# Finishing the last row group in two column halves: multiply, add, transpose, normalise and store

A Trainium2 kernel in raw Bass, reviewed for correctness before it was run.

## The reference

~~~python
import numpy as np
import jax
import jax.numpy as jnp
def _softmax(x, axis=-1):
    return jax.nn.softmax(x, axis=axis)
def _gelu(x):
    return jax.nn.gelu(x, approximate=True)
def _silu(x):
    return jax.nn.silu(x)
def _sigmoid(x):
    return jax.nn.sigmoid(x)
def _layernorm(x, axis=-1, eps=1e-05):
    m = jnp.mean(x, axis=axis, keepdims=True)
    v = jnp.var(x, axis=axis, keepdims=True)
    return (x - m) / jnp.sqrt(v + eps)
def _scatter_add(tgt, idx, src, axis=0):
    return tgt.at[idx].add(src)
def _segment_sum(src, seg, n):
    return jax.ops.segment_sum(src, seg, n)
kernel_name = 'mk_adj_resnorm_d1_adj_r2_6f2131'
def setup_inputs(seed: int=0):
    np.random.seed(seed)
    _w = jnp.asarray
    def _rec_inputs():
        import jax
        import jax.numpy as jnp
        _gk = jax.random.key(seed)
        x = 0.5 + 0.2887 * jax.random.normal(jax.random.fold_in(_gk, 1), (4096, 256), jnp.float32)
        _a = jax.random.bernoulli(jax.random.fold_in(_gk, 2), 0.00195312, (4096, 4096))
        _a = jnp.logical_or(_a, jnp.eye(4096, dtype=bool))
        _af = _a.astype(jnp.float32)
        _af = _af * jax.random.uniform(jax.random.fold_in(_gk, 3), (4096, 4096), jnp.float32, 0.05, 1)
        adj = _af
        return (x, adj)
    x, adj = _rec_inputs()
    def _L0_gnn_setup():
        import jax, jax.numpy as jnp
        import numpy as np
        N = 4096
        IN_C = 256
        OUT_C = 256
        key = jax.random.key(seed)
        k1, k2, k3 = jax.random.split(key, 3)
        adj_matrix = jax.random.uniform(k1, (N, N), dtype=jnp.float32)
        x = jax.random.uniform(k2, (N, IN_C), dtype=jnp.float32)
        weight = jax.random.uniform(k3, (IN_C, OUT_C), dtype=jnp.float32) / 4 - 0.125
        return {'x': x, 'adj_matrix': adj_matrix, 'weight': weight}
    _L0_gnn_all = _L0_gnn_setup()
    _L0_gnn_in = {k: v for k, v in _L0_gnn_all.items() if k in ('weight',)}
    del _L0_gnn_all
    return {'x': x, 'adj': adj, 'L0_gnn_weight': _L0_gnn_in['weight']}
def reference(x, adj, L0_gnn_weight):
    import jax
    import jax.numpy as jnp
    def _L0_gnn_ref(x, adj_matrix, weight):
        import jax, jax.numpy as jnp
        import numpy as np
        N = 4096
        IN_C = 256
        OUT_C = 256
        n = adj_matrix.shape[0]
        deg = jnp.sum(adj_matrix, axis=1)
        dinv = (deg + 1.0) ** (-0.5)
        aug = dinv[:, None] * (adj_matrix + jnp.eye(n, dtype=adj_matrix.dtype)) * dinv[None, :]
        return jax.nn.relu(aug @ x @ weight)
    x = _layernorm(x + _L0_gnn_ref(x, adj, L0_gnn_weight), axis=-1)
    return x
_drawn_inputs = setup_inputs
def setup_inputs(seed=0):
    import zlib
    import numpy as np
    out = dict(_drawn_inputs(seed))
    spreads = {}
    factors = {}
    for name, (base, spread) in spreads.items():
        noise = np.random.default_rng([zlib.crc32(name.encode()), seed]).standard_normal(out[name].shape)
        drawn = base * np.exp(spread * noise) if base else spread * noise
        out[name] = jnp.asarray(drawn.astype(out[name].dtype))
    for name, factor in factors.items():
        out[name] = (out[name] * factor).astype(out[name].dtype)
    return out
~~~

## The kernel before

This version passed the check below.

~~~python
import concourse.bass as bass
from concourse import mybir
from contextlib import ExitStack
P = 128
N = 4096
C = 256
CT = C // P
R = 512
T = R // P
B = N // R
BLK = T * R
HALF = BLK // 2
EPS = 1e-5
RAW_SLOTS = 4
SPLIT_SLOTS = 2
NAT_SLOTS = 3
XT_SLOTS = 2
X_SLOTS = 5
EARLY = 3
def low(k):
    return max(k + 1, 2)
def start(k):
    return sum(low(r) for r in range(k))
def upper(k):
    return sum(B - low(r) for r in range(k))
STREAM1 = [(0, 0), (1, 0), (2, 0), (0, 1), (1, 1), (2, 1), (3, 0), (2, 2),
           (3, 1), (3, 2), (4, 0), (3, 3), (4, 1), (4, 2), (4, 3), (5, 0), (4, 4)]
STREAM1 += [(k, j) for k in range(B) for j in range(low(k)) if (k, j) not in STREAM1]
AHEAD = [3, 7, 11, 16]
def place(k, j):
    return STREAM1.index((k, j))
BY_VECTOR = [1, 3, 5, upper(1) + 1, upper(1) + 3, upper(1) + 5, upper(2) + 4]
PHASE1 = start(B)
TOTAL = B * B
ORDER = [3, 6, 2, 5, 1, 4, 0]
def schedule():
    rows = [(k, [(place(k, j), j) for j in range(low(k))]) for k in range(B)]
    n = PHASE1
    for k in ORDER:
        rows.append((k, [(n + i, low(k) + i) for i in range(B - low(k))]))
        n += B - low(k)
    return rows
def nat_turns(k):
    left, slots = B - 1 - k, k - 1 if k > EARLY else k + 1
    turns = [left // slots + (i < left % slots) for i in range(slots)]
    return turns + [0] * (k + 1 - slots)
def build(nc, at, nat, xt, w, x, out):
    f32 = mybir.dt.float32
    f32r = mybir.dt.float32r
    ALU = mybir.AluOpType
    ACT = mybir.ActivationFunctionType
    AX = mybir.AxisListType
    ctx = ExitStack()
    with ctx:
        def sb(name, shape, dt=f32):
            return ctx.enter_context(nc.sbuf_tensor(name, shape, dt))
        def bank(name):
            return ctx.enter_context(nc.psum_tensor(name, [P, 512], f32))
        def sem(name):
            return ctx.enter_context(nc.semaphore(name))
        raw = sb("raw", [P, RAW_SLOTS * BLK])
        hi = sb("hi", [P, SPLIT_SLOTS * BLK], f32r)
        lo = sb("lo", [P, SPLIT_SLOTS * BLK], f32r)
        hi_f = hi[:, :].bitcast(f32)
        natx = sb("natx", [P, NAT_SLOTS * BLK])
        y = sb("y", [P, N // P, 2, C], f32r)
        y_f = y[:, :, :, :].bitcast(f32)
        xw = sb("xw", [P, N // P, C])
        colsum = sb("colsum", [P, BLK])
        folded = sb("folded", [P, R])
        xts = sb("xts", [P, XT_SLOTS, CT, R])
        ws = sb("ws", [P, CT, C])
        ones = sb("ones", [P, 1])
        ident = sb("ident", [P, P])
        natsum = sb("natsum", [P, B, T, B])
        natdeg = sb("natdeg", [P, T])
        deg = sb("deg", [P, T])
        root = sb("root", [P, 2, T])
        inv = sb("inv", [P, T])
        tmp = sb("tmp", [P, T])
        dinv = sb("dinv", [P, N // P])
        stats = sb("stats", [P, 2, T, 6])
        moments = sb("moments", [P, 2, T, 2])
        var = sb("var", [P, 2, T])
        rstd = sb("rstd", [P, T])
        zmain = [[bank(f"z{s}{c}") for c in range(CT)] for s in range(2)]
        side = [bank(f"side{h}") for h in range(2)]
        deg_bank = bank("degsum")
        w_loaded = sem("w_loaded")
        xt_loaded = [sem(f"xt_loaded{s}") for s in range(XT_SLOTS)]
        raw_loaded = [sem(f"raw_loaded{s}") for s in range(RAW_SLOTS)]
        nat_loaded = [sem(f"nat_loaded{s}") for s in range(NAT_SLOTS)]
        x_loaded = [sem(f"x_loaded{s}") for s in range(X_SLOTS)]
        stored = [sem(f"stored{s}") for s in range(X_SLOTS)]
        raw_ready = sem("raw_ready")
        ident_zero = sem("ident_zero")
        ident_ready = sem("ident_ready")
        consts = sem("consts")
        xw_done = sem("xw_done")
        xw_copied = sem("xw_copied")
        diag_ready = sem("diag_ready")
        hi_ready = sem("hi_ready")
        lo_ready = sem("lo_ready")
        halves_used = sem("halves_used")
        summed = sem("summed")
        fold_done = sem("fold_done")
        nat_summed = sem("nat_summed")
        nat_summed_v = sem("nat_summed_v")
        deg_summed = sem("deg_summed")
        var_ready = sem("var_ready")
        root_ready = sem("root_ready")
        dinv_ready = sem("dinv_ready")
        yhi_ready = sem("yhi_ready")
        y_ready = sem("y_ready")
        z_copied = sem("z_copied")
        z_added = sem("z_added")
        turned = sem("turned")
        relu_done = sem("relu_done")
        normed = sem("normed")
        step = sem("step")
        DIAG = [place(k, k) for k in range(B)]
        ROWS = schedule()
        FINISH = [B - 1] + ORDER
        LAST = [ROWS[B - 1 + e][1][-1][0] for e in range(B)]
        SUMMED = {place(k, j): start(k) - k + max(j, 1) for k in range(B) for j in range(low(k))}
        def raw_at(n, a=0, size=BLK):
            return raw[:, bass.ds((n % RAW_SLOTS) * BLK + a, size)]
        def split_at(tensor, n, a=0, size=BLK):
            return tensor[:, bass.ds((n % SPLIT_SLOTS) * BLK + a, size)]
        def zbanks(g):
            return side if g == 2 else zmain[g % 2]
        def zt(k):
            return xw[:, k * T:(k + 1) * T, :].rearrange("p t c -> p (t c)").rearrange(
                "p (c r) -> p c r", c=CT)
        def xslot(e):
            s = e % X_SLOTS
            return natx[:, s * T * C:(s + 1) * T * C].rearrange("p (t c) -> p t c", c=C)
        def relu_slot(e):
            return xts[:, e % XT_SLOTS, :, :].rearrange("p c r -> p (c r)").rearrange(
                "p (t c) -> p t c", c=C)
        def sweep(eng, start, stop, body):
            if stop - start >= 3:
                with eng.Fori(start, stop) as n:
                    body(n)
            else:
                for n in range(start, stop):
                    body(n)
        block = ctx.enter_context(nc.Block())
        @block.sync
        def _(sp):
            sp.dma_start(ws[:, :, :], w).then_inc(w_loaded, 16)
            def load_xt(b):
                if b >= XT_SLOTS:
                    sp.wait_ge(xw_done, 2 * (b - XT_SLOTS) + 2)
                sp.dma_start(xts[:, b % XT_SLOTS, :, :], xt[b]).then_inc(xt_loaded[b % XT_SLOTS], 16)
            def load_raw(n):
                if n >= RAW_SLOTS:
                    sp.wait_ge(lo_ready, 2 * (n - RAW_SLOTS) + 2)
                    if n - RAW_SLOTS <= DIAG[4]:
                        sp.wait_ge(summed, SUMMED[n - RAW_SLOTS])
                sp.dma_start(raw_at(n), at[n]).then_inc(raw_loaded[n % RAW_SLOTS], 16)
            def load_nat(m):
                if m >= NAT_SLOTS:
                    former = m - NAT_SLOTS
                    vector = sum(v <= former for v in BY_VECTOR)
                    if former in BY_VECTOR:
                        sp.wait_ge(nat_summed_v, vector)
                    else:
                        sp.wait_ge(nat_summed, former - vector + 1)
                s = m % NAT_SLOTS
                sp.dma_start(natx[:, s * BLK:(s + 1) * BLK], nat[m]).then_inc(nat_loaded[s], 16)
            def load_nats(k, first, stop):
                for i in range(first, stop):
                    load_nat(upper(k) + i)
            load_xt(0)
            load_xt(1)
            load_raw(0)
            load_raw(3)
            for i in range(B - low(0)):
                load_nat(i)
                if i + 2 < B - 2:
                    load_xt(i + 2)
            load_raw(1)
            load_xt(6)
            load_raw(2)
            load_xt(7)
            load_raw(4)
            load_nats(1, 0, 6)
            load_raw(5)
            load_nats(2, 0, 3)
            load_raw(7)
            load_raw(6)
            load_nats(2, 3, 5)
            load_raw(8)
            load_nats(3, 0, 1)
            load_raw(9)
            load_nats(3, 1, 2)
            load_raw(11)
            load_nats(3, 2, 3)
            load_raw(10)
            load_nats(3, 3, 4)
            load_raw(12)
            load_nats(4, 0, 1)
            load_raw(13)
            load_nats(4, 1, 2)
            load_raw(14)
            load_nats(4, 2, 3)
            load_raw(16)
            load_raw(15)
            for k in range(5, B):
                i = 0
                for j, turns in enumerate(nat_turns(k)):
                    if place(k, j) > DIAG[4]:
                        load_raw(place(k, j))
                    load_nats(k, i, i + turns)
                    i += turns
            sp.wait_ge(nat_summed, upper(B) - len(BY_VECTOR))
            def load_x(e):
                if e >= X_SLOTS:
                    sp.wait_ge(stored[e % X_SLOTS], 16 * (e // X_SLOTS))
                sp.dma_start(xslot(e), x[FINISH[e]]).then_inc(x_loaded[e % X_SLOTS], 16)
            def store(e):
                sp.wait_ge(normed, T * (e + 1))
                sp.dma_start(out[FINISH[e]], xslot(e)).then_inc(stored[e % X_SLOTS], 16)
            for e in range(X_SLOTS):
                load_x(e)
            n = PHASE1
            for e in range(B):
                stop = min(TOTAL, LAST[e] + RAW_SLOTS + 5)
                for i in range(n, stop):
                    load_raw(i)
                n = max(n, stop)
                store(e)
                if e + X_SLOTS < B:
                    load_x(e + X_SLOTS)
            for s in range(X_SLOTS):
                sp.wait_ge(stored[s], 16 * len(range(s, B, X_SLOTS)))
        @block.gpsimd
        def _(pool):
            nc.gpsimd.memset(ident[:, :], 0.0).then_inc(ident_zero, 1)
            pool.wait_ge(ident_zero, 1)
            nc.gpsimd.affine_select(out=ident[:, :], in_=ident[:, :], compare_op=ALU.not_equal, fill=1.0,
                                    base=0, pattern=[[-1, P]], channel_multiplier=1).then_inc(ident_ready, 1)
            with pool.Fori(0, TOTAL // RAW_SLOTS) as i:
                for s in range(RAW_SLOTS):
                    pool.wait_ge(raw_loaded[s], 16 * (i + 1))
                    pool.sem_inc(raw_ready, 1)
        @block.scalar
        def _(act):
            def round_hi(n):
                act.wait_ge(raw_ready, n + 1)
                for h in range(2):
                    if not isinstance(n, int) or n >= SPLIT_SLOTS:
                        act.wait_ge(halves_used, 2 * (n - SPLIT_SLOTS) + h + 1)
                    nc.scalar.activation(split_at(hi, n, h * HALF, HALF), raw_at(n, h * HALF, HALF),
                                         ACT.Copy).then_inc(hi_ready, 1)
            def round_diag(k):
                act.wait_ge(diag_ready, k + 1)
                round_hi(DIAG[k])
            def sum_nat(k, i):
                m = upper(k) + i
                s = m % NAT_SLOTS
                act.wait_ge(nat_loaded[s], 16 * (m // NAT_SLOTS + 1))
                if m == 0:
                    act.wait_ge(consts, 1)
                for t in range(T):
                    a = natx[:, s * BLK + t * R:s * BLK + (t + 1) * R]
                    last = nc.scalar.activation(a, a, ACT.Copy, accum_out=natsum[:, k, t, i:i + 1])
                last.then_inc(nat_summed, 1)
            def copy_xw(b):
                for h in range(2):
                    act.wait_ge(xw_done, 2 * b + h + 1)
                    nc.scalar.activation(xw[:, b * T + 2 * h:b * T + 2 * h + 2, :], side[h][:, :],
                                         ACT.Copy).then_inc(xw_copied, 1)
            def take_root(i, src):
                act.wait_ge(var_ready, i + 1)
                nc.scalar.activation(root[:, i % 2, :], src, ACT.Sqrt).then_inc(root_ready, 1)
            def hi_of_y(k):
                act.wait_ge(dinv_ready, k + 1)
                for t in range(k * T, (k + 1) * T):
                    nc.scalar.activation(y[:, t, 0, :], xw[:, t, :], ACT.Copy,
                                         scale=dinv[:, t:t + 1]).then_inc(yhi_ready, 1)
            def round_y(k):
                take_root(k, deg[:, :])
                hi_of_y(k)
            def copy_z(k):
                act.wait_ge(halves_used, 2 * place(k, low(k) - 1) + 2)
                act.wait_ge(y_ready, k + 1)
                for c in range(CT):
                    last = nc.scalar.activation(zt(k)[:, c, :], zbanks(k)[c][:, :], ACT.Copy)
                last.then_inc(z_copied, 1)
            def relu(e):
                k = FINISH[e]
                if e >= XT_SLOTS:
                    act.wait_ge(var_ready, B + e - XT_SLOTS + 1)
                for t in range(T):
                    act.wait_ge(turned, T * e + t // 2 * 2 + 2)
                    nc.scalar.activation(relu_slot(e)[:, t, :], side[t // 2][:, t % 2 * C:(t % 2 + 1) * C],
                                         ACT.Relu, scale=dinv[:, k * T + t:k * T + t + 1]).then_inc(relu_done, 1)
            act.wait_ge(consts, 1)
            nc.scalar.activation(root[:, 0, 0:1], ones[:, :], ACT.Sqrt)
            copy_xw(0)
            copy_xw(1)
            sum_nat(0, 0)
            copy_xw(2)
            round_diag(0)
            copy_xw(3)
            sum_nat(0, 2)
            copy_xw(4)
            sum_nat(0, 4)
            copy_xw(5)
            round_y(0)
            round_hi(1)
            sum_nat(1, 0)
            copy_xw(6)
            round_hi(2)
            sum_nat(1, 2)
            copy_xw(7)
            sum_nat(1, 4)
            round_hi(3)
            round_y(1)
            round_diag(1)
            sum_nat(2, 0)
            sum_nat(2, 1)
            round_hi(5)
            copy_z(0)
            round_hi(6)
            copy_z(1)
            sum_nat(2, 2)
            sum_nat(2, 3)
            round_diag(2)
            round_y(2)
            sum_nat(3, 0)
            round_hi(8)
            sum_nat(3, 1)
            round_hi(9)
            copy_z(2)
            sum_nat(3, 2)
            round_hi(10)
            sum_nat(3, 3)
            round_y(3)
            round_diag(3)
            sum_nat(4, 0)
            round_hi(12)
            round_hi(13)
            copy_z(3)
            sum_nat(4, 1)
            round_hi(14)
            sum_nat(4, 2)
            round_hi(15)
            round_y(4)
            round_diag(4)
            for k in range(5, B):
                n0 = start(k)
                i = 0
                first = 0
                for j, turns in enumerate(nat_turns(k)[:k]):
                    if turns or j < 2:
                        if place(k, j) > DIAG[4]:
                            round_hi(place(k, j))
                        first = j + 1
                    if j == 1:
                        copy_z(k - 1)
                    for _ in range(turns):
                        sum_nat(k, i)
                        i += 1
                sweep(act, n0 + first, n0 + k, round_hi)
                round_y(k)
                round_diag(k)
            n = PHASE1
            for busy in sorted({PHASE1, *(n + 2 for n in LAST), *(n + 4 for n in LAST)}):
                sweep(act, n, min(busy + 1, TOTAL), round_hi)
                n = busy + 1
                if busy == PHASE1:
                    copy_z(B - 1)
                for e in range(B):
                    if busy == LAST[e] + 4:
                        take_root(B + e, var[:, e % 2, :])
                    if busy == LAST[e] + 2:
                        relu(e)
        @block.vector
        def _(dve):
            chain = [0]
            def link(instruction):
                chain[0] += 1
                instruction.then_inc(step, 1)
                dve.wait_ge(step, chain[0])
            nc.vector.memset(ones[:, :], 1.0)
            nc.vector.memset(natsum[:, :, :, :], 0.0).then_inc(consts, 1)
            def wait_block(n):
                if isinstance(n, int) and n in AHEAD:
                    dve.wait_ge(raw_loaded[n % RAW_SLOTS], 16 * (n // RAW_SLOTS + 1))
                else:
                    dve.wait_ge(raw_ready, n + 1)
            def add_identity(k):
                n = DIAG[k]
                wait_block(n)
                if k == 0:
                    dve.wait_ge(ident_ready, 1)
                s = n % RAW_SLOTS * BLK
                a = raw[:, s:s + (T - 1) * (R + P)].rearrange("p (u c) -> p u c", u=T - 1)[:, :, 0:P]
                b = raw[:, s + (T - 1) * (R + P):s + BLK]
                nc.vector.tensor_tensor(a, a, ident[:, :].unsqueeze(1).broadcast_to([P, T - 1, P]), ALU.add)
                nc.vector.tensor_tensor(b, b, ident[:, :], ALU.add).then_inc(diag_ready, 1)
                dve.wait_ge(diag_ready, k + 1)
            def sum_first(k):
                if k < 2:
                    add_identity(k)
                if k:
                    dve.wait_ge(fold_done, k)
                wait_block(place(k, 1))
                nc.vector.tensor_tensor(colsum[:, :], raw_at(place(k, 0)), raw_at(place(k, 1)),
                                        ALU.add).then_inc(summed, 1)
            def sum_next(n, former):
                wait_block(n)
                dve.wait_ge(summed, former)
                nc.vector.tensor_tensor(colsum[:, :], colsum[:, :], raw_at(n), ALU.add).then_inc(summed, 1)
            def sum_nat(k, i):
                m = upper(k) + i
                s = m % NAT_SLOTS
                dve.wait_ge(nat_loaded[s], 16 * (m // NAT_SLOTS + 1))
                nc.vector.tensor_reduce(natsum[:, k, :, i],
                                        natx[:, s * BLK:(s + 1) * BLK].rearrange("p (t r) -> p t r", t=T),
                                        AX.X, ALU.add).then_inc(nat_summed_v, 1)
            def fold(k):
                dve.wait_ge(summed, SUMMED[place(k, low(k) - 1)])
                link(nc.vector.tensor_tensor(colsum[:, 0:HALF], colsum[:, 0:HALF], colsum[:, HALF:BLK], ALU.add))
                if k:
                    dve.wait_ge(deg_summed, k)
                nc.vector.tensor_tensor(folded[:, :], colsum[:, 0:R], colsum[:, R:2 * R],
                                        ALU.add).then_inc(fold_done, 1)
            def take_half(n, h):
                dve.wait_ge(hi_ready, 2 * n + h + 1)
                nc.vector.tensor_tensor(split_at(lo, n, h * HALF, HALF), raw_at(n, h * HALF, HALF),
                                        split_at(hi_f, n, h * HALF, HALF), ALU.subtract).then_inc(lo_ready, 1)
            def take_lo(n):
                take_half(n, 0)
                take_half(n, 1)
            def refine(i, d, result):
                dve.wait_ge(root_ready, i + 1)
                dve.wait_ge(var_ready, i + 1)
                link(nc.vector.reciprocal(inv[:, :], root[:, i % 2, :]))
                link(nc.vector.scalar_tensor_tensor(out=tmp[:, :], in0=inv[:, :], scalar=-0.5, in1=inv[:, :],
                                                    op0=ALU.mult, op1=ALU.mult))
                link(nc.vector.tensor_tensor(tmp[:, :], tmp[:, :], d, ALU.mult))
                return nc.vector.scalar_tensor_tensor(out=result, in0=tmp[:, :], scalar=1.5, in1=inv[:, :],
                                                      op0=ALU.add, op1=ALU.mult)
            def scale_factors(k):
                dve.wait_ge(nat_summed, upper(k + 1) - sum(v < upper(k + 1) for v in BY_VECTOR))
                if k < EARLY:
                    dve.wait_ge(nat_summed_v, sum(v < upper(k + 1) for v in BY_VECTOR))
                link(nc.vector.tensor_reduce(natdeg[:, :], natsum[:, k, :, :], AX.X, ALU.add))
                dve.wait_ge(deg_summed, k + 1)
                nc.vector.tensor_tensor(deg[:, :], deg_bank[:, 0:T], natdeg[:, :], ALU.add).then_inc(var_ready, 1)
                refine(k, deg[:, :], dinv[:, k * T:(k + 1) * T]).then_inc(dinv_ready, 1)
            def lo_of_y(k):
                dve.wait_ge(dinv_ready, k + 1)
                for t in range(k * T, (k + 1) * T):
                    dve.wait_ge(yhi_ready, t + 1)
                    last = nc.vector.scalar_tensor_tensor(out=y[:, t, 1, :], in0=xw[:, t, :],
                                                          scalar=dinv[:, t:t + 1], in1=y_f[:, t, 0, :],
                                                          op0=ALU.mult, op1=ALU.subtract)
                last.then_inc(y_ready, 1)
            def add_z(e):
                g = B - 1 + e
                a = zt(FINISH[e])
                dve.wait_ge(halves_used, 2 * LAST[e] + 2)
                dve.wait_ge(z_copied, FINISH[e] + 1)
                for c in range(CT):
                    last = nc.vector.tensor_tensor(a[:, c, :], a[:, c, :], zbanks(g)[c][:, :], ALU.add)
                last.then_inc(z_added, 1)
            def residual(e, tiles):
                xe = xslot(e)
                dve.wait_ge(x_loaded[e % X_SLOTS], 16 * (e // X_SLOTS + 1))
                for t in tiles:
                    dve.wait_ge(relu_done, T * e + t + 1)
                    last = nc.vector.tensor_tensor(xe[:, t, :], xe[:, t, :], relu_slot(e)[:, t, :], ALU.add)
                link(last)
                for t in tiles:
                    last = nc.vector.bn_stats(stats[:, e % 2, t, :], xe[:, t, :])
                link(last)
                for t in tiles:
                    last = nc.vector.bn_aggr(moments[:, e % 2, t, :], stats[:, e % 2, t, :])
                link(last)
                if T - 1 in tiles:
                    nc.vector.tensor_scalar(var[:, e % 2, :], moments[:, e % 2, :, 1], EPS, None, ALU.add).then_inc(var_ready, 1)
            def normalise(e):
                xe = xslot(e)
                link(refine(B + e, var[:, e % 2, :], rstd[:, :]))
                for t in range(T):
                    nc.vector.tensor_scalar(xe[:, t, :], xe[:, t, :], moments[:, e % 2, t, 0:1], rstd[:, t:t + 1],
                                            ALU.subtract, ALU.mult).then_inc(normed, 1)
            sum_first(0)
            fold(0)
            sum_nat(0, 1)
            take_lo(0)
            sum_nat(0, 3)
            sum_nat(0, 5)
            scale_factors(0)
            lo_of_y(0)
            take_lo(1)
            sum_first(1)
            fold(1)
            sum_nat(1, 1)
            take_lo(2)
            sum_nat(1, 3)
            sum_nat(1, 5)
            scale_factors(1)
            take_half(3, 0)
            lo_of_y(1)
            take_half(3, 1)
            sum_first(2)
            take_lo(4)
            add_identity(2)
            sum_next(7, SUMMED[7] - 1)
            take_lo(5)
            fold(2)
            take_lo(6)
            sum_nat(2, 4)
            scale_factors(2)
            take_half(7, 0)
            lo_of_y(2)
            take_half(7, 1)
            sum_first(3)
            take_lo(8)
            sum_next(9, SUMMED[9] - 1)
            take_lo(9)
            add_identity(3)
            sum_next(11, SUMMED[11] - 1)
            fold(3)
            take_lo(10)
            scale_factors(3)
            lo_of_y(3)
            take_lo(11)
            sum_first(4)
            take_lo(12)
            take_lo(13)
            sum_next(13, SUMMED[13] - 1)
            sum_next(14, SUMMED[14] - 1)
            take_lo(14)
            add_identity(4)
            sum_next(16, SUMMED[16] - 1)
            fold(4)
            take_lo(15)
            scale_factors(4)
            lo_of_y(4)
            take_lo(16)
            for k in range(5, B):
                n0 = start(k)
                sum_first(k)
                done = n0
                if n0 == DIAG[4]:
                    done = n0 + 1
                take_lo(done)
                for n in range(n0 + 2, done + 3):
                    sum_next(n, n - 1 - k)
                def middle(n, k=k):
                    take_lo(n)
                    sum_next(n + 2, n + 1 - k)
                sweep(dve, done + 1, n0 + k - 2, middle)
                take_lo(n0 + k - 2)
                add_identity(k)
                sum_next(n0 + k, n0 - 1)
                fold(k)
                take_lo(n0 + k - 1)
                scale_factors(k)
                lo_of_y(k)
                take_lo(n0 + k)
            n = PHASE1
            for busy in sorted({n + after for n in LAST for after in (1, 2, 3, 4)}):
                sweep(dve, n, min(busy + 1, TOTAL), take_lo)
                n = busy + 1
                for e in range(1, B):
                    if busy == LAST[e] + 1:
                        add_z(e)
                for e in range(B):
                    if busy == LAST[e] + 2:
                        residual(e, (0, 1))
                    elif busy == LAST[e] + 3:
                        residual(e, (2, 3))
                    elif busy == LAST[e] + 4:
                        normalise(e)
        @block.tensor
        def _(pe):
            def multiply_x(b):
                s = b % XT_SLOTS
                if b == 0:
                    pe.wait_ge(w_loaded, 16)
                pe.wait_ge(xt_loaded[s], 16 * (b // XT_SLOTS + 1))
                for h in range(2):
                    if b:
                        pe.wait_ge(xw_copied, 2 * (b - 1) + h + 1)
                    for q in range(2):
                        t = 2 * h + q
                        for c in range(CT):
                            last = nc.tensor.matmul(side[h][:, q * C:(q + 1) * C],
                                                    xts[:, s, c, t * P:(t + 1) * P], ws[:, c, :],
                                                    start=(c == 0), stop=(c == CT - 1))
                    last.then_inc(xw_done, 1)
            def sum_degrees(k):
                pe.wait_ge(fold_done, k + 1)
                if k == 0:
                    pe.wait_ge(consts, 1)
                else:
                    pe.wait_ge(var_ready, k)
                for t in range(T):
                    last = nc.tensor.matmul(deg_bank[:, t:t + 1], folded[:, t * P:(t + 1) * P], ones[:, :],
                                            start=True, stop=True)
                last.then_inc(deg_summed, 1)
            def multiply(g, n, j, first, last):
                z = zbanks(g)
                if first and g == 2:
                    pe.wait_ge(xw_copied, 2 * B)
                elif first and 3 <= g < B + 2:
                    pe.wait_ge(z_copied, g - 1)
                elif first and g >= B + 2:
                    pe.wait_ge(z_added, g - B - 1)
                pe.wait_ge(y_ready, j + 1)
                for h in range(2):
                    pe.wait_ge(lo_ready, 2 * n + h + 1)
                    for u in range(h * T // 2, (h + 1) * T // 2):
                        a = n % SPLIT_SLOTS * BLK + u * R
                        opens, closes = first and u == 0, last and u == T - 1
                        for c in range(CT):
                            y_hi = y[:, j * T + u, 0, c * P:(c + 1) * P]
                            y_lo = y[:, j * T + u, 1, c * P:(c + 1) * P]
                            nc.tensor.matmul(z[c][:, :], y_hi, hi[:, a:a + R], start=opens, stop=False)
                            nc.tensor.matmul(z[c][:, :], y_hi, lo[:, a:a + R], start=False, stop=False)
                            done = nc.tensor.matmul(z[c][:, :], y_lo, hi[:, a:a + R], start=False, stop=closes)
                    done.then_inc(halves_used, 1)
            def turn_back(e):
                k = FINISH[e]
                if e:
                    pe.wait_ge(z_added, e)
                    pe.wait_ge(relu_done, T * e)
                else:
                    pe.wait_ge(z_copied, B)
                    pe.wait_ge(xw_copied, 2 * B)
                for t in range(T):
                    for c in range(CT):
                        a = t % 2 * C + c * P
                        last = nc.tensor.transpose(side[t // 2][:, a:a + P], zt(k)[:, c, t * P:(t + 1) * P],
                                                   ident[:, :])
                    last.then_inc(turned, 1)
            for b in range(B - 2):
                multiply_x(b)
            for n, (k, j) in enumerate(STREAM1):
                if n == 0:
                    sum_degrees(0)
                for row in range(1, B):
                    if n == DIAG[row] - 1:
                        sum_degrees(row)
                multiply(k, n, j, j == 0, j == low(k) - 1)
                if n == 0:
                    multiply_x(B - 2)
                    multiply_x(B - 1)
            for g in range(B, len(ROWS)):
                k, blocks = ROWS[g]
                for n, j in blocks:
                    multiply(g, n, j, (n, j) == blocks[0], (n, j) == blocks[-1])
                    for e in range(B):
                        if n == LAST[e] + 1:
                            turn_back(e)
            turn_back(B - 1)
def kernel(x, adj, L0_gnn_weight):
    import numpy as np
    import concourse.bacc as bacc
    from concourse.bass_utils import run_bass_kernel_spmd
    x, adj, weight = (np.asarray(a) for a in (x, adj, L0_gnn_weight))
    tiles = adj.reshape(B, T, P, B, T, P)
    numbered = sorted((n, k, j) for k, blocks in schedule() for n, j in blocks)
    stream = [(k, j) for _, k, j in numbered]
    summed_only = [(k, j) for k in range(B) for j in range(low(k), B)]
    at = np.stack([tiles[k, :, :, j].transpose(3, 2, 0, 1).reshape(P, BLK) for k, j in stream])
    nat = np.stack([tiles[k, :, :, j].transpose(1, 0, 2, 3).reshape(P, BLK) for k, j in summed_only])
    xt = np.ascontiguousarray(x.reshape(B, R, 2, P).transpose(0, 3, 2, 1))
    xn = np.ascontiguousarray(x.reshape(B, T, P, C).transpose(0, 2, 1, 3))
    wn = np.ascontiguousarray(weight.reshape(2, P, C).transpose(1, 0, 2))
    nc = bacc.Bacc("TRN2", target_bir_lowering=False, num_devices=1)
    arrays = {"in_at": at, "in_nat": nat, "in_xt": xt, "in_w": wn, "in_x": xn}
    aps = [nc.dram_tensor(name, a.shape, mybir.dt.from_np(a.dtype), kind="ExternalInput").ap()
           for name, a in arrays.items()]
    aps.append(nc.dram_tensor("out", xn.shape, mybir.dt.float32, kind="ExternalOutput").ap())
    build(nc, *aps)
    r = run_bass_kernel_spmd(nc, [arrays], core_ids=[0])
    got = r.results[0]["out"]
    return np.ascontiguousarray(got.transpose(0, 2, 1, 3)).reshape(N, C)
~~~

## The change

The end of the kernel is a serial chain. After the last adjacency block come the accumulator add, the transpose back, relu, residual, normalisation and the store of a whole row group. The change closes the last row's main accumulation two blocks early and multiplies those two blocks separately for output rows 0–255 and 256–511, alternating between the two accumulator bank pairs. The first half can then go through its add, transpose, relu, normalisation and store while the second half is still being multiplied. The helpers take a tile range, and the semaphore counts of the last row group are extended to match.

~~~diff
--- before.py
+++ after.py
@@ -120,8 +120,9 @@
         step = sem("step")
         DIAG = [place(k, k) for k in range(B)]
         ROWS = schedule()
         FINISH = [B - 1] + ORDER
+        HALVES = [(0, T // 2), (T // 2, T)]
         LAST = [ROWS[B - 1 + e][1][-1][0] for e in range(B)]
         SUMMED = {place(k, j): start(k) - k + max(j, 1) for k in range(B) for j in range(low(k))}
         def raw_at(n, a=0, size=BLK):
             return raw[:, bass.ds((n % RAW_SLOTS) * BLK + a, size)]
@@ -219,10 +220,11 @@
                 if e >= X_SLOTS:
                     sp.wait_ge(stored[e % X_SLOTS], 16 * (e // X_SLOTS))
                 sp.dma_start(xslot(e), x[FINISH[e]]).then_inc(x_loaded[e % X_SLOTS], 16)
             def store(e):
-                sp.wait_ge(normed, T * (e + 1))
-                sp.dma_start(out[FINISH[e]], xslot(e)).then_inc(stored[e % X_SLOTS], 16)
+                for a, b in [(0, T)] if e < B - 1 else HALVES:
+                    sp.wait_ge(normed, T * e + b)
+                    sp.dma_start(out[FINISH[e]][:, a:b, :], xslot(e)[:, a:b, :]).then_inc(stored[e % X_SLOTS], 16)
             for e in range(X_SLOTS):
                 load_x(e)
             n = PHASE1
             for e in range(B):
@@ -233,9 +235,9 @@
                 store(e)
                 if e + X_SLOTS < B:
                     load_x(e + X_SLOTS)
             for s in range(X_SLOTS):
-                sp.wait_ge(stored[s], 16 * len(range(s, B, X_SLOTS)))
+                sp.wait_ge(stored[s], 16 * (len(range(s, B, X_SLOTS)) + (s == (B - 1) % X_SLOTS)))
         @block.gpsimd
         def _(pool):
             nc.gpsimd.memset(ident[:, :], 0.0).then_inc(ident_zero, 1)
             pool.wait_ge(ident_zero, 1)
@@ -271,11 +273,11 @@
                 for h in range(2):
                     act.wait_ge(xw_done, 2 * b + h + 1)
                     nc.scalar.activation(xw[:, b * T + 2 * h:b * T + 2 * h + 2, :], side[h][:, :],
                                          ACT.Copy).then_inc(xw_copied, 1)
-            def take_root(i, src):
+            def take_root(i, src, a=0, b=T):
                 act.wait_ge(var_ready, i + 1)
-                nc.scalar.activation(root[:, i % 2, :], src, ACT.Sqrt).then_inc(root_ready, 1)
+                nc.scalar.activation(root[:, i % 2, a:b], src[:, a:b], ACT.Sqrt).then_inc(root_ready, 1)
             def hi_of_y(k):
                 act.wait_ge(dinv_ready, k + 1)
                 for t in range(k * T, (k + 1) * T):
                     nc.scalar.activation(y[:, t, 0, :], xw[:, t, :], ACT.Copy,
@@ -288,13 +290,13 @@
                 act.wait_ge(y_ready, k + 1)
                 for c in range(CT):
                     last = nc.scalar.activation(zt(k)[:, c, :], zbanks(k)[c][:, :], ACT.Copy)
                 last.then_inc(z_copied, 1)
-            def relu(e):
+            def relu(e, a=0, b=T):
                 k = FINISH[e]
                 if e >= XT_SLOTS:
                     act.wait_ge(var_ready, B + e - XT_SLOTS + 1)
-                for t in range(T):
+                for t in range(a, b):
                     act.wait_ge(turned, T * e + t // 2 * 2 + 2)
                     nc.scalar.activation(relu_slot(e)[:, t, :], side[t // 2][:, t % 2 * C:(t % 2 + 1) * C],
                                          ACT.Relu, scale=dinv[:, k * T + t:k * T + t + 1]).then_inc(relu_done, 1)
             act.wait_ge(consts, 1)
@@ -367,18 +369,22 @@
                 sweep(act, n0 + first, n0 + k, round_hi)
                 round_y(k)
                 round_diag(k)
             n = PHASE1
-            for busy in sorted({PHASE1, *(n + 2 for n in LAST), *(n + 4 for n in LAST)}):
-                sweep(act, n, min(busy + 1, TOTAL), round_hi)
+            for busy in sorted({PHASE1, *(n + 2 for n in LAST[:-1]), *(n + 4 for n in LAST[:-1])}):
+                sweep(act, n, busy + 1, round_hi)
                 n = busy + 1
                 if busy == PHASE1:
                     copy_z(B - 1)
-                for e in range(B):
+                for e in range(B - 1):
                     if busy == LAST[e] + 4:
                         take_root(B + e, var[:, e % 2, :])
                     if busy == LAST[e] + 2:
                         relu(e)
+            sweep(act, n, TOTAL, round_hi)
+            for h, (a, b) in enumerate(HALVES):
+                relu(B - 1, a, b)
+                take_root(2 * B - 1 + h, var[:, (B - 1) % 2, :], a, b)
         @block.vector
         def _(dve):
             chain = [0]
             def link(instruction):
@@ -435,40 +441,40 @@
                                         split_at(hi_f, n, h * HALF, HALF), ALU.subtract).then_inc(lo_ready, 1)
             def take_lo(n):
                 take_half(n, 0)
                 take_half(n, 1)
-            def refine(i, d, result):
+            def refine(i, d, result, a=0, b=T):
                 dve.wait_ge(root_ready, i + 1)
                 dve.wait_ge(var_ready, i + 1)
-                link(nc.vector.reciprocal(inv[:, :], root[:, i % 2, :]))
-                link(nc.vector.scalar_tensor_tensor(out=tmp[:, :], in0=inv[:, :], scalar=-0.5, in1=inv[:, :],
+                link(nc.vector.reciprocal(inv[:, a:b], root[:, i % 2, a:b]))
+                link(nc.vector.scalar_tensor_tensor(out=tmp[:, a:b], in0=inv[:, a:b], scalar=-0.5, in1=inv[:, a:b],
                                                     op0=ALU.mult, op1=ALU.mult))
-                link(nc.vector.tensor_tensor(tmp[:, :], tmp[:, :], d, ALU.mult))
-                return nc.vector.scalar_tensor_tensor(out=result, in0=tmp[:, :], scalar=1.5, in1=inv[:, :],
-                                                      op0=ALU.add, op1=ALU.mult)
+                link(nc.vector.tensor_tensor(tmp[:, a:b], tmp[:, a:b], d[:, a:b], ALU.mult))
+                return nc.vector.scalar_tensor_tensor(out=result[:, a:b], in0=tmp[:, a:b], scalar=1.5,
+                                                      in1=inv[:, a:b], op0=ALU.add, op1=ALU.mult)
             def scale_factors(k):
                 dve.wait_ge(nat_summed, upper(k + 1) - sum(v < upper(k + 1) for v in BY_VECTOR))
                 if k < EARLY:
                     dve.wait_ge(nat_summed_v, sum(v < upper(k + 1) for v in BY_VECTOR))
                 link(nc.vector.tensor_reduce(natdeg[:, :], natsum[:, k, :, :], AX.X, ALU.add))
                 dve.wait_ge(deg_summed, k + 1)
                 nc.vector.tensor_tensor(deg[:, :], deg_bank[:, 0:T], natdeg[:, :], ALU.add).then_inc(var_ready, 1)
-                refine(k, deg[:, :], dinv[:, k * T:(k + 1) * T]).then_inc(dinv_ready, 1)
+                refine(k, deg, dinv[:, k * T:(k + 1) * T]).then_inc(dinv_ready, 1)
             def lo_of_y(k):
                 dve.wait_ge(dinv_ready, k + 1)
                 for t in range(k * T, (k + 1) * T):
                     dve.wait_ge(yhi_ready, t + 1)
                     last = nc.vector.scalar_tensor_tensor(out=y[:, t, 1, :], in0=xw[:, t, :],
                                                           scalar=dinv[:, t:t + 1], in1=y_f[:, t, 0, :],
                                                           op0=ALU.mult, op1=ALU.subtract)
                 last.then_inc(y_ready, 1)
-            def add_z(e):
-                g = B - 1 + e
-                a = zt(FINISH[e])
-                dve.wait_ge(halves_used, 2 * LAST[e] + 2)
+            def add_z(e, g, n, a=0, b=T):
+                z = zt(FINISH[e])
+                dve.wait_ge(halves_used, 2 * n + 2)
                 dve.wait_ge(z_copied, FINISH[e] + 1)
                 for c in range(CT):
-                    last = nc.vector.tensor_tensor(a[:, c, :], a[:, c, :], zbanks(g)[c][:, :], ALU.add)
+                    last = nc.vector.tensor_tensor(z[:, c, a * P:b * P], z[:, c, a * P:b * P],
+                                                   zbanks(g)[c][:, a * P:b * P], ALU.add)
                 last.then_inc(z_added, 1)
             def residual(e, tiles):
                 xe = xslot(e)
                 dve.wait_ge(x_loaded[e % X_SLOTS], 16 * (e // X_SLOTS + 1))
@@ -481,14 +487,15 @@
                 link(last)
                 for t in tiles:
                     last = nc.vector.bn_aggr(moments[:, e % 2, t, :], stats[:, e % 2, t, :])
                 link(last)
-                if T - 1 in tiles:
-                    nc.vector.tensor_scalar(var[:, e % 2, :], moments[:, e % 2, :, 1], EPS, None, ALU.add).then_inc(var_ready, 1)
-            def normalise(e):
+            def variance(e, a=0, b=T):
+                nc.vector.tensor_scalar(var[:, e % 2, a:b], moments[:, e % 2, a:b, 1], EPS, None,
+                                        ALU.add).then_inc(var_ready, 1)
+            def normalise(e, i, a=0, b=T):
                 xe = xslot(e)
-                link(refine(B + e, var[:, e % 2, :], rstd[:, :]))
-                for t in range(T):
+                link(refine(i, var[:, e % 2, :], rstd, a, b))
+                for t in range(a, b):
                     nc.vector.tensor_scalar(xe[:, t, :], xe[:, t, :], moments[:, e % 2, t, 0:1], rstd[:, t:t + 1],
                                             ALU.subtract, ALU.mult).then_inc(normed, 1)
             sum_first(0)
             fold(0)
@@ -566,21 +573,30 @@
                 scale_factors(k)
                 lo_of_y(k)
                 take_lo(n0 + k)
             n = PHASE1
-            for busy in sorted({n + after for n in LAST for after in (1, 2, 3, 4)}):
-                sweep(dve, n, min(busy + 1, TOTAL), take_lo)
+            for busy in sorted({n + after for n in LAST[:-1] for after in (1, 2, 3, 4)}):
+                sweep(dve, n, busy + 1, take_lo)
                 n = busy + 1
-                for e in range(1, B):
+                for e in range(1, B - 1):
                     if busy == LAST[e] + 1:
-                        add_z(e)
-                for e in range(B):
+                        add_z(e, B - 1 + e, LAST[e])
+                for e in range(B - 1):
                     if busy == LAST[e] + 2:
                         residual(e, (0, 1))
                     elif busy == LAST[e] + 3:
                         residual(e, (2, 3))
+                        variance(e)
                     elif busy == LAST[e] + 4:
-                        normalise(e)
+                        normalise(e, B + e)
+            sweep(dve, n, TOTAL, take_lo)
+            add_z(B - 1, 2 * B - 2, TOTAL - 3)
+            dve.wait_ge(z_added, B - 1)
+            for h, (a, b) in enumerate(HALVES):
+                add_z(B - 1, 2 * B - 1 + h, TOTAL - 2 + h, a, b)
+                residual(B - 1, range(a, b))
+                variance(B - 1, a, b)
+                normalise(B - 1, 2 * B - 1 + h, a, b)
         @block.tensor
         def _(pe):
             def multiply_x(b):
                 s = b % XT_SLOTS
@@ -627,20 +643,44 @@
                             nc.tensor.matmul(z[c][:, :], y_hi, hi[:, a:a + R], start=opens, stop=False)
                             nc.tensor.matmul(z[c][:, :], y_hi, lo[:, a:a + R], start=False, stop=False)
                             done = nc.tensor.matmul(z[c][:, :], y_lo, hi[:, a:a + R], start=False, stop=closes)
                     done.then_inc(halves_used, 1)
-            def turn_back(e):
+            def multiply_last():
+                _, blocks = ROWS[-1]
+                for r, (a, b) in enumerate(HALVES):
+                    z = zbanks(2 * B - 1 + r)
+                    pe.wait_ge(z_added, B - 2 + r)
+                    for n, j in blocks[-2:]:
+                        pe.wait_ge(y_ready, j + 1)
+                        for u in range(T):
+                            if r == 0:
+                                pe.wait_ge(lo_ready, 2 * n + u // (T // 2) + 1)
+                            if r == 1 and n == TOTAL - 2 and u == T // 2:
+                                turn_back(B - 1, 0, T // 2)
+                            at = n % SPLIT_SLOTS * BLK + u * R
+                            opens = n == TOTAL - 2 and u == 0
+                            closes = n == TOTAL - 1 and u == T - 1
+                            for c in range(CT):
+                                y_hi = y[:, j * T + u, 0, c * P:(c + 1) * P]
+                                y_lo = y[:, j * T + u, 1, c * P:(c + 1) * P]
+                                zr = z[c][:, a * P:b * P]
+                                h, l = hi[:, at + a * P:at + b * P], lo[:, at + a * P:at + b * P]
+                                nc.tensor.matmul(zr, y_hi, h, start=opens, stop=False)
+                                nc.tensor.matmul(zr, y_hi, l, start=False, stop=False)
+                                done = nc.tensor.matmul(zr, y_lo, h, start=False, stop=closes)
+                    done.then_inc(halves_used, 2)
+            def turn_back(e, a=0, b=T):
                 k = FINISH[e]
                 if e:
-                    pe.wait_ge(z_added, e)
+                    pe.wait_ge(z_added, e if e < B - 1 else B - 1 + b // (T // 2))
                     pe.wait_ge(relu_done, T * e)
                 else:
                     pe.wait_ge(z_copied, B)
                     pe.wait_ge(xw_copied, 2 * B)
-                for t in range(T):
+                for t in range(a, b):
                     for c in range(CT):
-                        a = t % 2 * C + c * P
-                        last = nc.tensor.transpose(side[t // 2][:, a:a + P], zt(k)[:, c, t * P:(t + 1) * P],
+                        s = t % 2 * C + c * P
+                        last = nc.tensor.transpose(side[t // 2][:, s:s + P], zt(k)[:, c, t * P:(t + 1) * P],
                                                    ident[:, :])
                     last.then_inc(turned, 1)
             for b in range(B - 2):
                 multiply_x(b)
@@ -656,13 +696,15 @@
                     multiply_x(B - 1)
             for g in range(B, len(ROWS)):
                 k, blocks = ROWS[g]
                 for n, j in blocks:
-                    multiply(g, n, j, (n, j) == blocks[0], (n, j) == blocks[-1])
-                    for e in range(B):
+                    if n < TOTAL - 2:
+                        multiply(g, n, j, (n, j) == blocks[0], (n, j) == blocks[-1] or n == TOTAL - 3)
+                    for e in range(B - 1):
                         if n == LAST[e] + 1:
                             turn_back(e)
-            turn_back(B - 1)
+            multiply_last()
+            turn_back(B - 1, T // 2, T)
 def kernel(x, adj, L0_gnn_weight):
     import numpy as np
     import concourse.bacc as bacc
     from concourse.bass_utils import run_bass_kernel_spmd
~~~

## The check

The check is the build for the chip, then a run in the instruction-level simulator with its race detector on. The run must end, and the outputs must be finite and agree with the reference within bounds. The ways it can end:

A. it passes
B. a data race: two accesses to the same memory (SBUF, PSUM or DRAM) that nothing orders, a PSUM bank conflict among them
C. a semaphore race: a wait that different increments can meet, or an increment or clear that is not ordered with a wait and can change what the wait sees
D. deadlock or hang: instructions wait on each other for ever, whether the build finds the cycle, the simulator stops, or the run times out
E. NaN or inf turns up in an output or on the way
F. wrong values: finite, but they differ from the reference by more than the check allows
G. a read of memory that was never written or still holds another tile's data, or an access out of bounds
H. the build refuses the kernel: no space, an operand or instruction that the hardware rules do not allow, or a check of the builder such as low-precision accumulation
I. the chip stops the program with an error

## The review, before the run

Numbers used: `TOTAL` = 64, `LAST` = [36, 40, 41, 46, 48, 54, 57, 63], `FINISH` = [7, 3, 6, 2, 5, 1, 4, 0]. The last row is g = 14, with blocks 58–63.

**Accumulator banks.** Blocks 58–61 go to `zbanks(14)` = `zmain[0]`, and the group closes through `n == TOTAL - 3`. `multiply_last` uses `zbanks(15)` = `zmain[1]` for r = 0 and `zbanks(16)` = `zmain[0]` for r = 1.
- `pe.wait_ge(z_added, B - 2 + r)` waits for 6, then 7. The sixth increment is `add_z(6)`, the last reader of `zmain[1]`. The seventh is the add of blocks 58–61, the last reader of `zmain[0]`.
- VectorE therefore never reads a bank that PE is writing.
- Each half opens with `start` at n = 62, u = 0 and closes at n = 63, u = 3 in both c banks. Only the written columns are read.
- The transposes in the middle of r = 1 go to `side[0]`, a different bank from the open group.

**`halves_used`.** Blocks 0–61 give 124. Each half adds 2 after both of its blocks, giving 126 and 128. The waits are 124, 126 and 128 in the three `add_z` calls. `round_hi(63)` needs at most 124, so nothing waits on a skipped value.

**`z_added`.** The loop gives 6, the partial add 7, and the halves 8 and 9. `turn_back` asks for `B - 1 + b // (T // 2)` = 8, then 9. The VectorE read after write on `zt(0)` is closed by `dve.wait_ge(z_added, B - 1)`. The two halves then touch disjoint columns.

**Split operands.** `lo_ready` is awaited at 125–128 during r = 0. In r = 1 PE reads the same `hi` and `lo` slots, which nothing writes again. Offset `u * R + a * P` selects output rows a..b within source tile u, which matches the layout of `at`.

**`var_ready` and `root_ready`.**
- `var_ready` counts 8 + 7 + 2 = 17. `take_root(15)` and `take_root(16)` wait for 16 and 17.
- The root slots are 1 and 0, with columns 0:2 and 2:4, and `refine` reads the same ones.
- Earlier readers of those slots, `refine(13)` and `refine(14)`, precede the increments in VectorE order.
- `relu(7)` waits for 14, which is `variance(5)`, so its `xts` slot is free.

**Side banks.** `turned` reaches 30 after tiles 0–1 and 32 after tiles 2–3, exactly what `relu` waits for. `turn_back(7, ...)` waits for `relu_done` 28, so row group 6 has left `side`. ScalarE reads `side[0]` while PE later writes `side[1]`.

**Deadlock.**
- PE stops in r = 1 at u = 2 for `z_added` 8. That add needs only `halves_used` 126, already posted.
- VectorE's first normalise needs `take_root(15)`, which ScalarE issues directly after the first `relu`.
- PE's final `turn_back` needs `z_added` 9, which needs 128, posted just before it.
- The tail sweeps on ScalarE and VectorE both start at n = 62, so no block is skipped or repeated.

**Stores.** The `normed` waits are 30 and 32. The two DMAs read disjoint SBUF columns and write interleaved but disjoint DRAM rows. Both increment `stored[2]` and may be in flight together. The only later wait is the total, 16 * (2 + 1) = 48, so no partial count is relied upon. The earlier wait in `load_x(7)` for 16 precedes both.

**Operands and numerics.** Slices of full range leave the earlier calls unchanged. `deg` and `rstd` are passed as tensors and sliced inside. The sum is only regrouped in fp32, which is harmless.

**Least trusted place.** `done.then_inc(halves_used, 2)` is the only compute increment that is not 1. The Trainium skill's main page says compute semaphores go by 1, so a builder restriction is conceivable. DMA increments already pass a value through the same call, and the arithmetic is right. The second doubt is whether the detector treats the interleaved DRAM stores exactly.

Chances: A 86%, B 4%, C 2%, D 2%, E 0.5%, F 1.5%, G 1%, H 2.5%, I 0.5%.

Forecast: A.

## The result

The version passed the check.

## An earlier try

An earlier version of this change failed with a data race:

~~~text
PsumBankConflict: PSUM bank conflict (core 0): DVE READ(z00) and the earlier PE WRITE(z00) both use PSUM bank 0, partitions 0-31, and nothing orders them: the earlier instruction is PE instruction #1691 and engine DVE is only synchronized with PE instructions through #1688. Two engines may not access one 2048-byte PSUM bank within the same 32-partition quadrant at the same time, reads included and whether or not their bytes overlap (here partitions 0-127 on PE and 0-127 on DVE): the bank is one single-ported RAM per partition and the hardware does not arbitrate. On trn2 the NEFF runs to completion and NRT reports TRAINIUM_NC_ERROR_TYPE_PSUM_COLLISION (NRT_EXEC_COMPLETED_WITH_ERR, code 1004), a colliding read can return corrupted data and a colliding Activation or DVE write is mostly dropped; measured for every pairing of a PE write, an Activation read or write and a DVE read or write in one block, clean across quadrants and across banks. Order the two with a semaphore wait, or put them on different banks. (neuron-cc's scheduler fences such pairs, in a pass concourse does not run; Tile serializes the accesses to each PSUM bank.)
[cut]
~~~

From that version to this one:

~~~diff
--- before.py
+++ after.py
@@ -467,10 +467,9 @@
                                                           scalar=dinv[:, t:t + 1], in1=y_f[:, t, 0, :],
                                                           op0=ALU.mult, op1=ALU.subtract)
                 last.then_inc(y_ready, 1)
-            def add_z(e, a=0, b=T):
-                g = B - 1 + e
+            def add_z(e, g, n, a=0, b=T):
                 z = zt(FINISH[e])
-                dve.wait_ge(halves_used, 2 * LAST[e] + (2 if b == T else 0))
+                dve.wait_ge(halves_used, 2 * n + 2)
                 dve.wait_ge(z_copied, FINISH[e] + 1)
                 for c in range(CT):
                     last = nc.vector.tensor_tensor(z[:, c, a * P:b * P], z[:, c, a * P:b * P],
@@ -580,7 +579,7 @@
                 n = busy + 1
                 for e in range(1, B - 1):
                     if busy == LAST[e] + 1:
-                        add_z(e)
+                        add_z(e, B - 1 + e, LAST[e])
                 for e in range(B - 1):
                     if busy == LAST[e] + 2:
                         residual(e, (0, 1))
@@ -590,8 +589,10 @@
                     elif busy == LAST[e] + 4:
                         normalise(e, B + e)
             sweep(dve, n, TOTAL, take_lo)
+            add_z(B - 1, 2 * B - 2, TOTAL - 3)
+            dve.wait_ge(z_added, B - 1)
             for h, (a, b) in enumerate(HALVES):
-                add_z(B - 1, a, b)
+                add_z(B - 1, 2 * B - 1 + h, TOTAL - 2 + h, a, b)
                 residual(B - 1, range(a, b))
                 variance(B - 1, a, b)
                 normalise(B - 1, 2 * B - 1 + h, a, b)
@@ -644,9 +645,10 @@
                             done = nc.tensor.matmul(z[c][:, :], y_lo, hi[:, a:a + R], start=False, stop=closes)
                     done.then_inc(halves_used, 1)
             def multiply_last():
-                g, (k, blocks) = len(ROWS) - 1, ROWS[-1]
-                z = zbanks(g)
+                _, blocks = ROWS[-1]
                 for r, (a, b) in enumerate(HALVES):
+                    z = zbanks(2 * B - 1 + r)
+                    pe.wait_ge(z_added, B - 2 + r)
                     for n, j in blocks[-2:]:
                         pe.wait_ge(y_ready, j + 1)
                         for u in range(T):
@@ -655,20 +657,21 @@
                             if r == 1 and n == TOTAL - 2 and u == T // 2:
                                 turn_back(B - 1, 0, T // 2)
                             at = n % SPLIT_SLOTS * BLK + u * R
-                            closes = r == 1 and n == TOTAL - 1 and u == T - 1
+                            opens = n == TOTAL - 2 and u == 0
+                            closes = n == TOTAL - 1 and u == T - 1
                             for c in range(CT):
                                 y_hi = y[:, j * T + u, 0, c * P:(c + 1) * P]
                                 y_lo = y[:, j * T + u, 1, c * P:(c + 1) * P]
                                 zr = z[c][:, a * P:b * P]
                                 h, l = hi[:, at + a * P:at + b * P], lo[:, at + a * P:at + b * P]
-                                nc.tensor.matmul(zr, y_hi, h, start=False, stop=False)
+                                nc.tensor.matmul(zr, y_hi, h, start=opens, stop=False)
                                 nc.tensor.matmul(zr, y_hi, l, start=False, stop=False)
                                 done = nc.tensor.matmul(zr, y_lo, h, start=False, stop=closes)
                     done.then_inc(halves_used, 2)
             def turn_back(e, a=0, b=T):
                 k = FINISH[e]
                 if e:
-                    pe.wait_ge(z_added, e + (a > 0))
+                    pe.wait_ge(z_added, e if e < B - 1 else B - 1 + b // (T // 2))
                     pe.wait_ge(relu_done, T * e)
                 else:
                     pe.wait_ge(z_copied, B)
@@ -695,7 +698,7 @@
                 k, blocks = ROWS[g]
                 for n, j in blocks:
                     if n < TOTAL - 2:
-                        multiply(g, n, j, (n, j) == blocks[0], (n, j) == blocks[-1])
+                        multiply(g, n, j, (n, j) == blocks[0], (n, j) == blocks[-1] or n == TOTAL - 3)
                     for e in range(B - 1):
                         if n == LAST[e] + 1:
                             turn_back(e)
~~~

## Which parts matter

Each of these was run through the same check:

- the change without its part at lines 631 to 664 (from `def turn_back(e):`) of the kernel before: failed with a data race ("PsumBankConflict: PSUM bank conflict (core 0): DVE READ(z00) and the earlier PE WRITE(z00) both use PSUM bank 0, partitions 0-31, and nothing orders them: the earlier instruction is PE instruction #1653 and engine DVE is only synchronized with PE instructions through #1640. Two engines may not access one 2048-byte PSUM bank within the same 32-partition quadrant at the same time, reads included and whether or not their bytes overlap (here partitions 0-127 on PE and 0-127 on DVE): the bank is one single-ported RAM per partition and the hardware does not ar")

## Why

The change needs VectorE to read accumulator banks while PE is still multiplying. It holds because, at each such moment, the two engines are on different banks.

**Accumulator banks.** The last row group is g = 14, with blocks 58–63. Blocks 58–61 go to `zbanks(14)`, which is `zmain[0]`, and bank `z00` belongs to that pair. Three reads follow:
- `add_z(B - 1, 2 * B - 2, TOTAL - 3)` waits for `halves_used` 124, which block 61 posts. It then reads `zmain[0]`. PE's next accumulator writes are pass r = 0, into `zbanks(15)` = `zmain[1]`.
- The first-half add waits for 126 and reads `zmain[1]`. PE is by then in r = 1, writing `zbanks(16)` = `zmain[0]`.
- The second-half add waits for 128 and reads `zmain[0]`. After that PE only transposes into `side`.

PE comes back to each pair behind `pe.wait_ge(z_added, B - 2 + r)`. The value 6 means `add_z(6)` has left `zmain[1]`. The value 7 means the partial add has left `zmain[0]`.

**The earlier try decides this point.** It kept both halves in `zmain[0]` and let the first add start at `2 * LAST[e] + (2 if b == T else 0)` = 126. PE had no accumulator wait before r = 1, so nothing kept it from writing columns 256–511 of `z00` while VectorE read columns 0–255. The tool stopped on DVE READ(z00) against PE WRITE(z00), "reads included and whether or not their bytes overlap". Splitting by column was not enough, because the unit is bank and quadrant.

**The run without the PE part agrees.** There PE put blocks 62 and 63 into `zmain[0]` as before, while VectorE already read that pair at 124. The same conflict on `z00` was reported. The message does not say which statement reads; that the read is the partial add follows from the code.

**A small slip.** With `B - 2` in place of `B - 2 + r`, PE could start r = 1 in `zmain[0]` while the partial add was still reading it. The wait for `z_added` 8 inside `turn_back(B - 1, 0, T // 2)` comes only at u = 2, too late for u = 0 and 1. Not run.

**Accumulation bits.** Each pass sets `opens` on its first matmul in each of its two banks. The clear covers the whole bank, but the only other group there has already been read out.

**SBUF sum.** The halves read what the partial add wrote to `zt(0)`. `dve.wait_ge(z_added, B - 1)` orders that on VectorE. PE transposes columns 0–255 at 8 and columns 256–511 at 9, so the second add touches columns that the first transposes do not read.

**Counts.** `var_ready` ends at 17, and the two last `take_root` calls wait for 16 and 17. `normed` is awaited at 30 and 32. The two final stores share `stored[2]`, which receives 16 · 3 = 48, and the last wait asks for exactly that. With the old total of 32, the kernel could have ended before both halves had landed; not run.

**Not settled.** The part left out was the whole PE side, so no run isolates a single wait, the increment of 2, the store total or the split `root` columns. No run shows a time, so whether the tail became shorter is open.

## On a chip

The pass shows that the build and the simulator accept `done.then_inc(halves_used, 2)`, while the Trainium skill's main page says that compute semaphores increment by 1; nothing shown tells how a chip treats that matmul increment. Nothing shown tells what the split gains in time on a chip.

## The review in hindsight

The forecast of A was right. The deciding step was the bank trace: `zbanks(14)`, `zbanks(15)` and `zbanks(16)` resolved to real pairs, the wait `pe.wait_ge(z_added, B - 2 + r)` evaluated to 6 and 7, and the conclusion "VectorE therefore never reads a bank that PE is writing." Both failing runs broke exactly that property, on `z00`.

The check of `halves_used` at 124, 126 and 128 completed the argument, because it showed which writes each read waits for. Noting that PE stops at u = 2 for `z_added` 8, already obtainable from 126, ruled out a cycle between PE and VectorE there.

One weakness lies in the doubts that were named, although B had the largest chance after A. The review gave least trust to the increment of 2 on `halves_used` and second place to the interleaved stores. Neither is named by a tool message; both messages name the accumulator bank `z00`. The review proved those banks safe, but did not say that they are the fragile part, where one changed bank or wait value can bring the conflict back.

## What to carry to other kernels

When a result is split so that one engine drains the first part while PE produces the second, count banks rather than columns: the check refuses accesses by two engines to one PSUM bank and quadrant that nothing orders, even when their bytes are disjoint. For each early drain, write down the bank that is read, the bank PE writes next, and the wait value that lets PE return to the first. An early drain and the producer's move to another bank, or its wait for the drain, must change together; here the change without the producer's side failed.
